# A change to a kernel

A Trainium2 kernel in Tile for eight cores. Each change is traced through the code before it is run; then its result is given, and at the end why.

## The inputs

From the reference program:

~~~python
kernel_name = 'mk_seq_preln_d1_jaxref_r8_5134b7'
~~~

The reference program's inputs, by name, type and shape, before any split over the cores:

~~~text
L0_attn_x: bfloat16 [4, 1024, 128]
L0_attn_time_decay: bfloat16 [128]
L0_attn_time_mix_k: bfloat16 [1, 1, 128]
L0_attn_time_mix_v: bfloat16 [1, 1, 128]
L0_attn_time_mix_r: bfloat16 [1, 1, 128]
L0_attn_Wk: bfloat16 [128, 128]
L0_attn_Wv: bfloat16 [128, 128]
L0_attn_Wr: bfloat16 [128, 128]
L0_attn_Wo: bfloat16 [128, 128]
L0_attn_ln_g: bfloat16 [128]
L0_attn_ln_b: bfloat16 [128]
L0_ffn_ew: bfloat16 [6, 3]
L0_ffn_act_w: bfloat16 [6]
L0_ffn_We: bfloat16 [20, 128, 128]
L0_ffn_be: bfloat16 [20, 128]
L0_ffn_Wq: bfloat16 [6, 128, 128]
L0_ffn_Wk: bfloat16 [6, 128, 128]
L0_ffn_Wv: bfloat16 [6, 128, 128]
L0_ffn_Wo: bfloat16 [6, 128, 128]
L0_ffn_ln_g: bfloat16 [128]
L0_ffn_ln_b: bfloat16 [128]
~~~

## The kernel

This version passes the check below.

~~~python
import concourse.bass as bass
import concourse.tile as tile
from concourse import mybir
from concourse.masks import make_identity
FP = mybir.dt.float32
BF = mybir.dt.bfloat16
ACT = mybir.ActivationFunctionType
ALU = mybir.AluOpType
AX = mybir.AxisListType
NN = 6
GROUPS = [list(range(8))]
def input_shard_spec():
    return {"L0_attn_x": (("core_a", "core_b"), None, None)}
def edges():
    out, lind = [], 0
    for c in range(NN):
        n = min(c + 1, 5)
        s = c - n
        out.append((lind + n - 1, lind, lind + n // 2, c - 1, s, s + n // 2))
        lind += n
    return out
def kernel(tc, ins, outs):
    nc = tc.nc
    out = outs[0]
    V, S, G, T = nc.vector, nc.scalar, nc.gpsimd, nc.tensor
    E = edges()
    pid = nc.partition_id()
    half = pid % 2
    peer = nc.s_assert_within(pid + 1 - half - half, 0, 7)
    from contextlib import ExitStack
    with ExitStack() as st:
        cp = st.enter_context(tc.tile_pool(name="const", bufs=1))
        fr = ExitStack()
        fp = fr.enter_context(tc.tile_pool(name="front", bufs=1))
        S.preload_act_table_set("natural_log_exp_and_others")
        idb = cp.tile([128, 128], BF, name="idb")
        make_identity(nc, idb[:])
        xt = cp.tile([128, 8, 128], BF, name="xt")
        xsrc = ins["L0_attn_x"][0].rearrange("(t p) f -> p t f", p=128)
        w4 = fp.tile([128, 4, 128], BF, name="w4")
        vec = fp.tile([32, 128], BF, name="vec")
        V.memset(vec[:], 0.0)
        for i in range(2):
            nc.scalar.dma_start(out=xt[:, 4 * i : 4 * i + 4, :], in_=xsrc[:, 4 * i : 4 * i + 4, :])
        for i, n in ((0, "Wk"), (2, "Wr")):
            nc.scalar.dma_start(out=w4[:, i, :], in_=ins["L0_attn_" + n][:, :])
        nc.sync.dma_start(out=vec[4:5, :], in_=ins["L0_attn_ln_g"][None, :])
        nc.sync.dma_start(out=vec[5:6, :], in_=ins["L0_attn_ln_b"][None, :])
        nc.sync.dma_start(out=vec[0:1, :], in_=ins["L0_attn_time_mix_k"][0])
        nc.sync.dma_start(out=vec[2:3, :], in_=ins["L0_attn_time_mix_r"][0])
        nc.gpsimd.dma_start(out=vec[1:2, :], in_=ins["L0_attn_time_mix_v"][0])
        nc.gpsimd.dma_start(out=w4[:, 1, :], in_=ins["L0_attn_Wv"][:, :])
        nc.gpsimd.dma_start(out=vec[3:4, :], in_=ins["L0_attn_time_decay"][None, :])
        nc.gpsimd.dma_start(out=vec[6:26, :], in_=ins["L0_ffn_be"][:, :])
        nc.gpsimd.dma_start(out=w4[:, 3, :], in_=ins["L0_attn_Wo"][:, :])
        ew_b = fp.tile([128, 18], BF, name="ew_b")
        nc.gpsimd.dma_start(out=ew_b[:], in_=ins["L0_ffn_ew"].rearrange("c k -> (c k)").partition_broadcast(128))
        aw_b = fp.tile([128, 6], BF, name="aw_b")
        nc.gpsimd.dma_start(out=aw_b[:], in_=ins["L0_ffn_act_w"][:].partition_broadcast(128))
        We = fp.tile([128, 20, 128], BF, name="We")
        Wq = fp.tile([128, NN, 128], BF, name="Wq")
        Wk = fp.tile([128, NN, 128], BF, name="Wk")
        Wv = fp.tile([128, NN, 128], BF, name="Wv")
        Wo = fp.tile([128, NN, 128], BF, name="Wo")
        WoR = fp.tile([128, NN, 2, 128], BF, name="WoR")
        G.memset(WoR[:], 0.0)
        wesrc = ins["L0_ffn_We"].rearrange("e i o -> i e o")
        nc.sync.dma_start(out=We[:, 0:3, :], in_=wesrc[:, 0:3, :])
        for t_, n in ((Wq, "Wq"), (Wk, "Wk"), (Wv, "Wv")):
            nc.sync.dma_start(out=t_[:], in_=ins["L0_ffn_" + n].rearrange("c i o -> i c o"))
        nc.sync.dma_start(out=We[:, 3:10, :], in_=wesrc[:, 3:10, :])
        nc.sync.dma_start(out=We[:, 10:20, :], in_=wesrc[:, 10:20, :])
        nc.sync.dma_start(out=Wo[:], in_=ins["L0_ffn_Wo"].rearrange("c i o -> i c o"))
        for j in range(4):
            for g in range(2):
                r0 = 64 * g + 16 * j
                nc.sync.dma_start(
                    out=WoR[32 * j : 32 * j + 16, :, g, :],
                    in_=ins["L0_ffn_Wo"][:, r0 : r0 + 16, :].rearrange("c d o -> d c o"),
                )
        gln = cp.tile([128, 128], BF, name="gln")
        nc.gpsimd.dma_start(out=gln[:], in_=ins["L0_ffn_ln_g"][:].partition_broadcast(128))
        bln = cp.tile([128, 128], BF, name="bln")
        nc.gpsimd.dma_start(out=bln[:], in_=ins["L0_ffn_ln_b"][:].partition_broadcast(128))
        kone = cp.tile([128, 4, 32], BF, name="kone")
        G.memset(kone[:], 0.0)
        G.memset(kone[0:1, :, 0:1], 1.0)
        kcol = cp.tile([128, 1], FP, name="kcol")
        V.memset(kcol[:], 0.0)
        for j in range(4):
            V.memset(kcol[32 * j : 32 * j + 1, :], 1.0)
        zT = fp.tile([128, 1025], BF, name="zT")
        V.memset(zT[:, 0:1], 0.0)
        ones1 = cp.tile([1, 128], BF, name="ones1")
        V.memset(ones1[:], 1.0)
        onesw = cp.tile([128, 512], BF, name="onesw")
        V.memset(onesw[:], 1.0)
        warmt = cp.tile([128, 512], BF, name="warmt")
        V.memset(warmt[:], 0.0)
        hT = cp.tile([128, 1024], BF, name="hT")
        x1 = cp.tile([128, 8, 128], FP, name="x1")
        x1o = cp.tile([128, 4, 128], FP, name="x1o")
        Cqk = cp.tile([128, NN, 2, 2, 128], BF, name="Cqk")
        Cv = cp.tile([128, NN, 128], BF, name="Cv")
        WoS = cp.tile([128, NN, 128], BF, name="WoS")
        WoP = cp.tile([128, NN, 2, 128], BF, name="WoP")
        WeS = cp.tile([128, NN, 128], BF, name="WeS")
        qbr = cp.tile([128, NN, 2, 128], BF, name="qbr")
        G.memset(qbr[:], 0.0)
        nb = cp.tile([128, NN], FP, name="nb")
        nbrow = cp.tile([1, 128], BF, name="nbrow")
        kaug = [[cp.tile([128, 1024], BF, name=f"ka{c}_{g}") for g in range(2)] for c in range(NN)]
        vaug = [cp.tile([128, 8, 8, 32], BF, name=f"va{c}") for c in range(NN)]
        sel = cp.tile([128, 4, 32], BF, name="sel")
        mw = [[cp.tile([128, 2, 4, 32], BF, name=f"mw{a}{g}") for g in range(2)] for a in range(2)]
        Wqa = cp.tile([128, NN, 2, 4, 32], BF, name="Wqa")
        Wka = cp.tile([128, NN, 2, 4, 32], BF, name="Wka")
        Wvs = cp.tile([128, NN, 128], BF, name="Wvs")
        WeT = cp.tile([128, 16, 128], BF, name="WeT")
        colsb = cp.tile([128, 32], BF, name="colsb")
        nbe = cp.tile([128, NN], FP, name="nbe")
        bv = cp.tile([128, NN], BF, name="bv")
        nb5 = cp.tile([128, 1], BF, name="nb5")
        used = sorted({e for r in E for e in r[:3]})
        slot_of = {e: i for i, e in enumerate(used)}
        def weT(e):
            return WeT[:, slot_of[e], :]
        with tc.tile_pool(name="fps", bufs=4, space=bass.MemoryType.PSUM) as pp, tc.tile_pool(
            name="fps1", bufs=2, space=bass.MemoryType.PSUM
        ) as pp1:
            mv1 = fp.tile([128, 8, 2], FP, name="mv1")
            rs1 = fp.tile([128, 8], FP, name="rs1")
            z = [[fp.tile([128, 128], BF, name=f"z{t}") for t in range(4 * i, 4 * i + 4)] for i in range(2)]
            ek = fp.tile([128, 1024], FP, name="ek")
            kv = fp.tile([128, 1024], FP, name="kv")
            er = fp.tile([128, 1024], FP, name="er")
            den = fp.tile([128, 1024], FP, name="den")
            num = fp.tile([128, 1024], FP, name="num")
            gg = fp.tile([128, 1024], BF, name="gg")
            h = [[fp.tile([128, 128], BF, name=f"h{t}") for t in range(4 * i, 4 * i + 4)] for i in range(2)]
            mv2 = fp.tile([128, 8, 2], FP, name="mv2")
            rs2 = fp.tile([128, 8], FP, name="rs2")
            nm1 = fp.tile([128, 8], FP, name="nm1")
            nm2 = fp.tile([128, 8], FP, name="nm2")
            eps1 = 1e-5
            cols = fp.tile([128, 32], FP, name="cols")
            tmc = fp.tile([128, 3], FP, name="tmc")
            td = fp.tile([128, 1], FP, name="td")
            wm = [[fp.tile([128, 128], BF, name=f"wm{i}{x}") for x in range(2)] for i in range(3)]
            wT = fp.tile([128, 4, 128], BF, name="wT")
            def warm(n):
                p_ = pp1.tile([128, 512], FP, name="wm_p", tag="t")
                for _ in range(n):
                    T.matmul(p_[:], warmt[:, 0:128], warmt[:], start=True, stop=True)
            def stats(src, mv, rstd, hf, k1, k0):
                stt = fp.tile([128, 4, 6], FP, name="bnst", bufs=4)
                lo = 4 * hf
                for i in range(4):
                    V.bn_stats(stt[:, i, :], src(i))
                for i in range(4):
                    V.bn_aggr(mv[:, lo + i, :], stt[:, i, :])
                V.tensor_scalar(rstd[:, lo : lo + 4], mv[:, lo : lo + 4, 1], k1, k0, op0=ALU.mult, op1=ALU.add)
                S.activation(rstd[:, lo : lo + 4], rstd[:, lo : lo + 4], ACT.Ln)
                S.activation(rstd[:, lo : lo + 4], rstd[:, lo : lo + 4], ACT.Exp, scale=-0.5)
            def normalise(dst, src, mv, rstd, nm, hf, on_act):
                lo = 4 * hf
                if on_act:
                    V.scalar_tensor_tensor(
                        nm[:, lo : lo + 4], mv[:, lo : lo + 4, 0], -1.0, rstd[:, lo : lo + 4], op0=ALU.mult, op1=ALU.mult
                    )
                for i in range(4):
                    t = lo + i
                    if i not in on_act:
                        V.tensor_scalar(
                            dst[hf][i][:], src(i), mv[:, t, 0:1], rstd[:, t : t + 1], op0=ALU.subtract, op1=ALU.mult
                        )
                    else:
                        S.activation(
                            dst[hf][i][:], src(i), ACT.Identity, bias=nm[:, t : t + 1], scale=rstd[:, t : t + 1]
                        )
            def xsl(hf):
                return lambda i: xt[:, 4 * hf + i, :]
            def zp_t(hf):
                zp = pp1.tile([128, 4, 128], BF, name="zp", tag="t")
                for i in range(4):
                    T.transpose(zp[:, i, :], z[hf][i][:], idb[:])
                return zp
            def zT_evac(hf, zp):
                S.activation(
                    zT[:, 1 + 512 * hf : 513 + 512 * hf],
                    zp[:].rearrange("p t f -> p (t f)"),
                    ACT.Identity,
                    bias=cols[:, 5:6],
                    scale=cols[:, 4:5],
                )
            ps = {}
            def kvr(hf):
                for i in (0, 2, 1):
                    p_ = ps[hf, i] = pp.tile([128, 512], FP, name="pkvr", tag="m")
                    T.matmul(p_[:], wm[i][0][:], zT[:, 1 + 512 * hf : 513 + 512 * hf], start=True, stop=False)
                    T.matmul(p_[:], wm[i][1][:], zT[:, 512 * hf : 512 + 512 * hf], start=False, stop=True)
            def half_of(hf):
                return slice(512 * hf, 512 * hf + 512)
            def exps(hf):
                sl = half_of(hf)
                S.activation(ek[:, sl], ps[hf, 0][:], ACT.Exp)
                S.activation(er[:, sl], ps[hf, 2][:], ACT.Exp, scale=-1.0)
            tdb = td[:, 0:1].to_broadcast([128, 512])
            def den_part(hf):
                sl = half_of(hf)
                init = 0.0 if hf == 0 else den[:, 511:512]
                V.tensor_tensor_scan(den[:, sl], tdb, ek[:, sl], init, op0=ALU.mult, op1=ALU.add)
                V.tensor_scalar(er[:, sl], er[:, sl], 1.0, 1e18, op0=ALU.add, op1=ALU.min)
                V.scalar_tensor_tensor(er[:, sl], den[:, sl], 1e-8, er[:, sl], op0=ALU.add, op1=ALU.mult)
                S.activation(er[:, sl], er[:, sl], ACT.Ln)
                S.activation(er[:, sl], er[:, sl], ACT.Exp, scale=-1.0)
            def num_part(hf):
                sl = half_of(hf)
                init = 0.0 if hf == 0 else num[:, 511:512]
                V.tensor_tensor(out=kv[:, sl], in0=ps[hf, 1][:], in1=ek[:, sl], op=ALU.mult)
                V.tensor_tensor_scan(num[:, sl], tdb, kv[:, sl], init, op0=ALU.mult, op1=ALU.add)
            yps = {}
            def wo_part(hf):
                sl = half_of(hf)
                V.tensor_tensor(out=gg[:, sl], in0=num[:, sl], in1=er[:, sl], op=ALU.mult)
                yp = yps[hf] = pp.tile([128, 4, 128], FP, name="yp", tag="m")
                for i in range(4):
                    t = 4 * hf + i
                    T.matmul(yp[:, i, :], idb[:], xt[:, t, :], start=True, stop=False)
                    T.matmul(yp[:, i, :], gg[:, 128 * t : 128 * t + 128], wT[:, 3, :], start=False, stop=True)
            def ysl(hf):
                return lambda i: yps[hf][:, i, :]
            def hT_part(hf):
                hp = pp1.tile([128, 4, 128], BF, name="hp", tag="t")
                for i in range(4):
                    T.transpose(hp[:, i, :], h[hf][i][:], idb[:])
                off = half * 512 if hf == 0 else 512 - half * 512
                V.tensor_copy(hT[:, bass.ds(off, 512)], hp[:].rearrange("p t f -> p (t f)"))
            ew = fp.tile([128, 6, 3], FP, name="ew")
            ewq = fp.tile([128, 6], FP, name="ewq")
            aw = fp.tile([128, 6], FP, name="aw")
            def prep_cols():
                cols_p = pp1.tile([128, 32], BF, name="cols_p", tag="t")
                T.transpose(cols_p[:], vec[:, :], idb[0:32, 0:32])
                V.tensor_copy(cols[:], cols_p[:])
                V.tensor_scalar(tmc[:], cols[:, 0:3], -1.0, 1.0, op0=ALU.mult, op1=ALU.add)
                S.activation(td[:], cols[:, 3:4], ACT.Exp)
            def prep_w():
                wT_p = pp1.tile([128, 4, 128], BF, name="wT_p", tag="t")
                for i in (0, 2, 1, 3):
                    T.transpose(wT_p[:, i, :], w4[:, i, :], idb[:])
                V.tensor_copy(wT[:], wT_p[:])
                for i in (0, 2, 1):
                    V.tensor_scalar(wm[i][0][:], wT[:, i, :], cols[:, i : i + 1], None, op0=ALU.mult)
                    V.tensor_scalar(wm[i][1][:], wT[:, i, :], tmc[:, i : i + 1], None, op0=ALU.mult)
            def scaled(c):
                for a_, w_, s_ in ((Wqa, Wq, ewq[:, c : c + 1]), (Wka, Wk, ew[:, c, 1:2])):
                    G.tensor_scalar(
                        a_[:, c].rearrange("p g j e -> p (g j) e")[:, :, 1:17],
                        w_[:, c].rearrange("p (gj d) -> p gj d", d=16),
                        s_,
                        1.0,
                        op0=ALU.mult,
                        op1=ALU.mult,
                    )
                G.tensor_scalar(Wvs[:, c, :], Wv[:, c, :], ew[:, c, 2:3], 1.0, op0=ALU.mult, op1=ALU.mult)
            def we_t(i0, n):
                wp = pp1.tile([128, 4, 128], BF, name="wp", tag="t")
                for i in range(n):
                    T.transpose(wp[:, i, :], We[:, used[i0 + i], :], idb[:])
                S.copy(WeT[:, i0 : i0 + n, :], wp[:, 0:n, :])
            def comp_qk_mm(p_, c):
                T.matmul(p_[:, 0:256], weT(E[c][0]), Wqa[:, c].rearrange("p g j e -> p (g j e)"), start=True, stop=True)
                T.matmul(p_[:, 256:512], weT(E[c][1]), Wka[:, c].rearrange("p g j e -> p (g j e)"), start=True, stop=True)
            def qb_mm(p_, c0):
                for i in range(2):
                    T.matmul(
                        p_[:, 256 * i : 256 * i + 256],
                        colsb[:, 6 + E[c0 + i][0] : 7 + E[c0 + i][0]],
                        Wqa[:, c0 + i].rearrange("p g j e -> p (g j e)"),
                        start=True,
                        stop=True,
                    )
            def cv_mm(p_, c0, n):
                for i in range(n):
                    T.matmul(
                        p_[:, 128 * i : 128 * i + 128], weT(E[c0 + i][2]), Wvs[:, c0 + i, :], start=True, stop=True
                    )
            def comp_qk(c):
                p_ = pp.tile([128, 512], FP, name="cq_p", tag="m")
                comp_qk_mm(p_, c)
                S.copy(Cqk[:, c].rearrange("p q g e -> p (q g e)"), p_[:])
            G.memset(Wqa[:], 0.0)
            G.memset(Wka[:], 0.0)
            ET = mybir.EngineType
            with tc.manual_schedule(engines={ET.PE, ET.Activation, ET.DVE}):
                warm(6)
                for hf in range(2):
                    stats(xsl(hf), mv1, rs1, hf, 1.0 + eps1, eps1 * eps1)
                prep_cols()
                normalise(z, xsl(0), mv1, rs1, nm1, 0, (1,))
                prep_w()
                zp0 = zp_t(0)
                zT_evac(0, zp0)
                normalise(z, xsl(1), mv1, rs1, nm1, 1, (1, 3))
                zp1 = zp_t(1)
                kvr(0)
                exps(0)
                zT_evac(1, zp1)
                V.tensor_copy(ew[:].rearrange("p c k -> p (c k)"), ew_b[:])
                V.tensor_scalar(ewq[:], ew[:, :, 0], 0.25, None, op0=ALU.mult)
                V.tensor_copy(aw[:], aw_b[:])
                V.tensor_copy(colsb[:], cols[:])
                den_part(0)
                num_part(0)
                kvr(1)
                exps(1)
                for c in range(NN):
                    scaled(c)
                wo_part(0)
                den_part(1)
                we_t(0, 3)
                we_t(3, 4)
                comp_qk(0)
                num_part(1)
                stats(ysl(0), mv2, rs2, 0, 1.0, 1e-5)
                wo_part(1)
                qb_p = pp.tile([1, 512], FP, name="qb_p", tag="m")
                qb_mm(qb_p, 0)
                S.copy(qbr[0:1, 0:2].rearrange("p c g e -> p (c g e)"), qb_p[:])
                normalise(h, ysl(0), mv2, rs2, nm2, 0, ())
                comp_qk(1)
                hT_part(0)
                stats(ysl(1), mv2, rs2, 1, 1.0, 1e-5)
                S.copy(x1[:, 0:4, :], yps[0][:])
                we_t(7, 4)
                comp_qk(2)
                we_t(11, 4)
                normalise(h, ysl(1), mv2, rs2, nm2, 1, ())
                warm(5)
                hT_part(1)
                S.copy(x1[:, 4:8, :], yps[1][:])
                cv_p = pp.tile([128, 512], FP, name="cv_p", tag="m")
                cv_mm(cv_p, 0, 4)
                S.copy(Cv[:, 0:4, :], cv_p[:].rearrange("p (c e) -> p c e", c=4))
            for j in range(4):
                G.tensor_copy(sel[:, j, :], idb[:, 32 * j + 16 : 32 * j + 17].to_broadcast([128, 32]))
            for a in range(2):
                for g in range(2):
                    G.memset(mw[a][g][:], 0.0)
            G.memset(vaug[0][:, :, :, 16:32].rearrange("p k h e -> p (k h) e"), 0.0)
            G.memset(vaug[0][:, :, :, 16:17].rearrange("p k h e -> p (k h) e"), 1.0)
            for c in range(NN):
                G.tensor_scalar(WoS[:, c, :], Wo[:, c, :], aw[:, c : c + 1], 1.0, op0=ALU.mult, op1=ALU.mult)
                G.tensor_scalar(
                    WoP[:, c].rearrange("p g o -> p (g o)"),
                    WoR[:, c].rearrange("p g o -> p (g o)"),
                    aw[:, c : c + 1],
                    1.0,
                    op0=ALU.mult,
                    op1=ALU.mult,
                )
                G.tensor_scalar(WeS[:, c, :], We[:, E[c][0], :], ew[:, c, 0:1], 1.0, op0=ALU.mult, op1=ALU.mult)
            for c in range(1, NN):
                G.memset(vaug[c][:, :, :, 16:32].rearrange("p k h e -> p (k h) e"), 0.0)
                G.memset(vaug[c][:, :, :, 16:17].rearrange("p k h e -> p (k h) e"), 1.0)
            G.tensor_copy(x1o[:], x1[:, bass.ds(half * 4, 4), :])
            for c in range(NN):
                G.tensor_scalar(
                    nbe[:, c : c + 1], cols[:, 6 + E[c][0] : 7 + E[c][0]], ew[:, c, 0:1], 1.0, op0=ALU.mult, op1=ALU.mult
                )
        fr.close()
        wk = st.enter_context(tc.tile_pool(name="work", bufs=2, reuse_waits="tile"))
        natp = st.enter_context(tc.tile_pool(name="natp", bufs=2, space=bass.MemoryType.PSUM, reuse_waits="tile"))
        stp = st.enter_context(tc.tile_pool(name="stp", bufs=3, space=bass.MemoryType.PSUM, reuse_waits="tile"))
        cxp = st.enter_context(tc.tile_pool(name="cxp", bufs=1, space=bass.MemoryType.PSUM, reuse_waits="tile"))
        own = {(-1, a): hT[:, 256 * a : 256 * a + 256] for a in range(2)}
        oth = {(-1, a): hT[:, 512 + 256 * a : 768 + 256 * a] for a in range(2)}
        for c in range(NN - 1):
            for a in range(2):
                own[c, a] = cp.tile([128, 256], BF, name=f"own{c}{a}")[:]
                if c < 3:
                    oth[c, a] = cp.tile([128, 256], BF, name=f"oth{c}{a}")[:]
        def src(n, q):
            return own[n, q] if q < 2 else oth[n, q - 2]
        cb = cxp.tile([128, 2, 256], FP, name="cb")
        qa, qm, pts, cns, rds, cts = {}, {}, {}, {}, {}, {}
        def cmm(o, w, m, start, stop):
            n = o.shape[0]
            for r in range(0, n, 32):
                e = min(n, r + 32)
                T.matmul(o[r:e], w[:, r:e], m, start=start, stop=stop)
        def make_k(c, g, b, with_box=False):
            box = []
            def pe():
                p_ = stp.tile([128, 512], FP, name="kp", tag="sp")
                box.append(p_)
                cmm(p_[:], Cqk[:, c, 1, g, :], hT[:, 512 * b : 512 * b + 512], start=True, stop=True)
            return (pe, lambda: S.add(kaug[c][g][:, 512 * b : 512 * b + 512], box[0][:], kcol[:, 0:1])) + (
                (box,) if with_box else ()
            )
        def evac(dve, o, i):
            if not dve:
                return lambda: S.copy(o, i())
            def f():
                V.tensor_copy(o, i())
            f.dve = True
            return f
        def make_kq(c, g, q, dve=False):
            box = []
            def pe():
                p_ = stp.tile([128, 256], FP, name="kp", tag="sp")
                box.append(p_)
                cmm(p_[:], kone[:].rearrange("p j e -> p (j e)"), onesw[:, 0:256], start=True, stop=False)
                cmm(p_[:], Cqk[:, c, 1, g, :], src(E[c][4], q), start=False, stop=True)
            return pe, evac(dve, kaug[c][g][:, 256 * q : 256 * q + 256], lambda: box[0][:])
        def make_v(c, qs, dve=False):
            n = E[c][5]
            box = []
            def pe():
                p_ = stp.tile([128, len(qs), 2, 128], FP, name="vp", tag="sp")
                box.append(p_)
                for x, q in enumerate(qs):
                    for i in range(2):
                        cmm(
                            p_[:, x, i, :], src(n, q)[:, 128 * i : 128 * i + 128], Cv[:, c, :], start=True, stop=True
                        )
            return pe, evac(
                dve,
                vaug[c][:, 2 * qs[0] : 2 * qs[0] + 2 * len(qs), :, 0:16],
                lambda: box[0][:].rearrange("p x t (h d) -> p (x t) h d", d=16),
            )
        def make_q(c, a, gs=(0, 1), with_box=False):
            box = []
            def pe():
                if 0 in gs:
                    qa[c, a] = wk.tile([128, 2, 256], BF, name="qa", bufs=4)
                p_ = stp.tile([128, len(gs), 256], FP, name="qp", tag="sp")
                box.append(p_)
                for i, g in enumerate(gs):
                    cmm(p_[:, i, :], qbr[:, c, g, :], onesw[:, 0:256], start=True, stop=False)
                    cmm(p_[:, i, :], Cqk[:, c, 0, g, :], own[c - 1, a], start=False, stop=True)
            return (pe, lambda: S.copy(qa[c, a][:, gs[0] : gs[-1] + 1, :], box[0][:])) + ((box,) if with_box else ())
        def late_qk(c):
            box = []
            def pe():
                p_ = stp.tile([128, 512], FP, name="lq", tag="sp")
                box.append(p_)
                comp_qk_mm(p_, c)
            return pe, lambda: S.copy(Cqk[:, c].rearrange("p q g e -> p (q g e)"), box[0][:])
        def late_v():
            box = []
            def pe():
                p_ = stp.tile([128, 256], FP, name="lv", tag="sp")
                box.append(p_)
                cv_mm(p_, 4, 2)
            return pe, lambda: S.copy(Cv[:, 4:6, :], box[0][:].rearrange("p (c e) -> p c e", c=2))
        def late_bv():
            box = []
            def pe():
                p_ = stp.tile([128, 8], FP, name="lbv", tag="sp")
                box.append(p_)
                for c in range(NN):
                    ev = E[c][2]
                    cmm(p_[:, c : c + 1], Wvs[:, c, :], colsb[:, 6 + ev : 7 + ev], start=True, stop=True)
            return pe, lambda: S.copy(bv[:], box[0][:, 0:NN])
        def late_nb():
            box = []
            def pe():
                p_ = stp.tile([128, 8], FP, name="lnb", tag="sp")
                box.append(p_)
                for c in range(NN):
                    cmm(p_[:, c : c + 1], WoS[:, c, :], bv[:, c : c + 1], start=True, stop=True)
            def act():
                V.tensor_tensor(out=nb[:], in0=box[0][:, 0:NN], in1=nbe[:], op=ALU.add)
                V.tensor_copy(nb5[:], nb[:, 5:6])
            act.dve = True
            return pe, act
        def late_row():
            box = []
            def pe():
                p_ = stp.tile([1, 128], FP, name="lrow", tag="sp")
                box.append(p_)
                cmm(p_[:], nb5[:], idb[:], start=True, stop=True)
            return pe, lambda: S.copy(nbrow[:], box[0][:])
        def late_qb(c0):
            box = []
            def pe():
                p_ = stp.tile([1, 512], FP, name="lb", tag="sp")
                box.append(p_)
                qb_mm(p_, c0)
            return pe, lambda: S.copy(qbr[0:1, c0 : c0 + 2].rearrange("p c g e -> p (c g e)"), box[0][:])
        def make_qm(c, a, g):
            box = []
            def pe():
                qm[c, a, g] = wk.tile([128, 256], BF, name="qm", bufs=3)
                p_ = stp.tile([128, 256], FP, name="q2", tag="sp")
                box.append(p_)
                cmm(p_[:], qbr[:, c, g, :], onesw[:, 0:256], start=True, stop=False)
                cmm(p_[:], Cqk[:, c, 0, g, :], own[c - 1, a], start=False, stop=False)
                for t in range(2):
                    cmm(
                        p_[:, 128 * t : 128 * t + 128],
                        mw[a][g][:, t].rearrange("p j e -> p (j e)"),
                        idb[:],
                        start=False,
                        stop=(t == 1),
                    )
            return pe, lambda: S.copy(qm[c, a, g][:], box[0][:])
        pmx = {}
        def nat_parts(c, a, g, u, pad):
            pr, t, kh = u // 4, (u // 2) % 2, u % 2
            if u == 0:
                pmx[c, a, g] = wk.tile([128, 2, 2, 4], FP, name="pm", bufs=3)
            pm = pmx[c, a, g]
            ns = natp.tile([128, 2, 512], FP, name="ns")
            def mm(i):
                left = pad if i == 0 else 0
                while left > 0:
                    n = min(512, left)
                    T.matmul(ns[0:32, 0, 0:n], idb[:, 0:32], hT[:, 0:n], start=True, stop=True)
                    left -= n
                rows = slice(64 * pr + 32 * i, 64 * pr + 32 * i + 32)
                T.matmul(
                    ns[:, i, :],
                    qa[c, a][rows, g, 128 * t : 128 * t + 128],
                    kaug[c][g][rows, 512 * kh : 512 * kh + 512],
                    start=True,
                    stop=True,
                )
            def red():
                V.tensor_reduce(pm[:, kh, t, 2 * pr : 2 * pr + 2], ns[:], axis=AX.X, op=ALU.max, negate=True)
                if u == 7:
                    V.tensor_tensor(out=mw[a][g][:, :, :, 0], in0=pm[:, 0], in1=pm[:, 1], op=ALU.min)
            return [lambda: mm(0), lambda: mm(1)], red
        EXP_ORDER = ((1, 0), (1, 1), (0, 0), (0, 1), (0, 2), (0, 3), (1, 2), (1, 3))
        def exp_parts(c, a, g, ue):
            pr, kc = EXP_ORDER[ue]
            mms, exps = [], []
            for i in range(2):
                hd = 4 * g + 2 * pr + i
                if kc == 0:
                    pts[c, a, hd] = wk.tile([128, 8, 256], BF, name="pt", bufs=12)
                pt = pts[c, a, hd]
                sp = stp.tile([128, 2, 256], FP, name="sp", tag="sp")
                rows = slice(64 * pr + 32 * i, 64 * pr + 32 * i + 32)
                k0 = 2 * kc
                for x in range(2):
                    def mm(sp=sp, x=x, rows=rows, kt=k0 + x):
                        T.matmul(
                            sp[:, x, :],
                            kaug[c][g][rows, 128 * kt : 128 * kt + 128],
                            qm[c, a, g][rows, :],
                            start=True,
                            stop=True,
                        )
                    mms.append(mm)
                exps.append(lambda sp=sp, pt=pt, k0=k0: S.activation(pt[:, k0 : k0 + 2, :], sp[:], ACT.Exp))
            return mms, exps
        begun = set()
        def ctx(c, a, g, pr, kc, last):
            for kt in (2 * kc, 2 * kc + 1):
                for i in range(2):
                    j = 2 * pr + i
                    hd = 4 * g + j
                    T.matmul(
                        cb[32 * j : 32 * j + 32, g, :],
                        vaug[c][:, kt, hd, :],
                        pts[c, a, hd][:, kt, :],
                        start=(c, a, hd) not in begun,
                        stop=last and kt % 2 == 1,
                    )
                    begun.add((c, a, hd))
        def post0(c, a, g):
            def act():
                cns[c, a, g] = wk.tile([128, 256], BF, name="cn", bufs=4)
                S.copy(cns[c, a, g][:], cb[:, g, :])
            return None, act
        def post1(c, a, g):
            box = []
            def pe():
                p_ = stp.tile([128, 256], FP, name="dn", tag="sp")
                box.append(p_)
                cmm(p_[:], sel[:].rearrange("p j e -> p (j e)"), cns[c, a, g][:], start=True, stop=True)
            def act():
                ld = wk.tile([128, 256], FP, name="ld")
                rd = rds[c, a, g] = wk.tile([128, 256], BF, name="rd")
                S.activation(ld[:], box[0][:], ACT.Ln)
                S.activation(rd[:], ld[:], ACT.Exp, scale=-1.0)
            return pe, act
        def post2(c, a, g):
            cts[c, a, g] = wk.tile([128, 256], BF, name="ct", bufs=4)
            (G if c < NN - 1 else V).tensor_tensor(out=cts[c, a, g][:], in0=cns[c, a, g][:], in1=rds[c, a, g][:], op=ALU.mult)
        def post3(c, a):
            box = []
            def pe():
                np_ = stp.tile([128, 256], FP, name="np_", tag="sp")
                box.append(np_)
                cmm(np_[:], WeS[:, c, :], own[c - 1, a], start=True, stop=False)
                for g in range(2):
                    cmm(np_[:], WoP[:, c, g, :], cts[c, a, g][:], start=False, stop=(g == 1))
            def act():
                S.add(own[c, a], box[0][:], nb[:, c : c + 1])
                if c < 3:
                    exchange(c, a)
            return pe, act
        def finish(c, a):
            ct = [cts[c, a, g] for g in range(2)]
            np_ = stp.tile([128, 2, 128], FP, name="nf", tag="sp")
            for t in range(2):
                T.matmul(np_[:, t, :], ones1[0:1, :], nbrow[0:1, :], start=True, stop=False)
                T.matmul(np_[:, t, :], own[c - 1, a][:, 128 * t : 128 * t + 128], WeS[:, c, :], start=False, stop=False)
                for g in range(2):
                    T.matmul(
                        np_[:, t, :], ct[g][:, 128 * t : 128 * t + 128], WoP[:, c, g, :], start=False, stop=(g == 1)
                    )
            stt = wk.tile([128, 2, 6], FP, name="fst")
            mv = wk.tile([128, 2, 2], FP, name="fmv")
            rs = wk.tile([128, 2], FP, name="frs")
            for t in range(2):
                V.bn_stats(stt[:, t, :], np_[:, t, :])
                V.bn_aggr(mv[:, t, :], stt[:, t, :])
            V.tensor_scalar(rs[:], mv[:, :, 1], 1e-6, None, op0=ALU.add)
            S.activation(rs[:], rs[:], ACT.Ln)
            S.activation(rs[:], rs[:], ACT.Exp, scale=-0.5)
            y = wk.tile([128, 2, 128], FP, name="fy")
            for t in range(2):
                V.tensor_scalar(
                    y[:, t, :], np_[:, t, :], mv[:, t, 0:1], rs[:, t : t + 1], op0=ALU.subtract, op1=ALU.mult
                )
            V.tensor_tensor(out=y[:], in0=y[:], in1=gln[:].unsqueeze(1).to_broadcast([128, 2, 128]), op=ALU.mult)
            V.tensor_tensor(out=y[:], in0=y[:], in1=bln[:].unsqueeze(1).to_broadcast([128, 2, 128]), op=ALU.add)
            fin = wk.tile([128, 2, 128], BF, name="fin")
            V.tensor_tensor(out=fin[:], in0=y[:], in1=x1o[:, 2 * a : 2 * a + 2, :], op=ALU.add)
            every = cp.tile([128, 8, 256], BF, name=f"ev{a}")
            with tc.collective(replica_groups=GROUPS, shared_outs=[every[:]], sems=1) as cc:
                (recv,) = cc.sems
                cc.remote_dma_broadcast_einops(
                    every[:], fin[:].rearrange("p t f -> p (t f)"), remote_sem=recv, repeat="R p f -> S p R f"
                )
                cc.wait_inc(recv, 16, acquire=[every[:]])
            dst = out.rearrange("b (h a t p) f -> a p (b h) t f", h=2, a=2, t=2)[a]
            for t in range(2):
                nc.sync.dma_start(out=dst[:, :, t], in_=every[:, :, 128 * t : 128 * t + 128])
        def exchange(c, a):
            rx = wk.tile([128, 8, 256], BF, name="rx", bufs=2)
            with tc.collective(replica_groups=GROUPS, shared_outs=[rx[:]], sems=1) as cc:
                (recv,) = cc.sems
                cc.remote_dma_broadcast_einops(rx[:], own[c, a], remote_sem=recv, repeat="R p f -> S p R f")
                cc.wait_inc(recv, 16, acquire=[rx[:]])
            G.tensor_copy(oth[c, a], rx[:, bass.ds(peer, 1), :].rearrange("p r f -> p (r f)"))
        phases = [(c, a, g) for c in range(NN) for a in range(2) for g in range(2)]
        NP = len(phases)
        LAG = 10
        steps = {}
        dves = {}
        cjobs = []
        def at(s, u, f, *args):
            steps.setdefault(8 * s + u, []).append((f, args))
        def kjobs(c):
            return [(make_k, c, g, b) for g in range(2) for b in range(2)]
        fill = [(make_k, 0, 1, 0), (make_k, 0, 1, 1), (make_v, 0, (0, 1)), (make_v, 0, (2, 3)), (make_q, 0, 1)]
        fill += kjobs(1) + [(late_qb, 2), (late_qk, 3), (late_v,)]
        for u, f in zip((0, 1, 2, 3, 4, 5, 5, 6, 6, 7, 7, 9), fill):
            at(0, u, *f)
        for u, f in zip((12, 14, 15), [(late_qk, 4), (late_qk, 5), (late_qb, 4)]):
            at(0, u, *f)
        kq = [(make_kq, c, g, q) for c in (2, 3, 4, 5) for g in range(2) for q in range(4)]
        for u, f in zip(
            (20, 22, 25, 33, 36, 37, 38, 39, 49, 52, 53, 54, 71, 73, 81, 84, 85, 86, 87, 89, 103, 105, 113, 116, 129, 132, 133, 134, 135, 137, 145, 148), kq
        ):
            at(0, u, *f, u % 8 in (4, 6))
        at(2, 5, late_bv)
        at(2, 7, late_nb)
        at(3, 1, late_row)
        vtick = {}
        for tk, c, qs in (
            (34, 1, (0,)),
            (41, 1, (2,)),
            (47, 1, (1,)),
            (55, 1, (3,)),
            *((t, 2, (i,)) for i, t in enumerate((65, 68, 69, 70))),
            *((t, 3, (i,)) for i, t in enumerate((97, 100, 101, 102))),
            *((t, 4, (i,)) for i, t in enumerate((117, 118, 119, 120))),
            *((t, 5, (i,)) for i, t in enumerate((149, 150, 151, 153))),
        ):
            at(0, tk, make_v, c, qs, c > 1 and tk % 8 in (4, 6))
            for q in qs:
                vtick[c, q] = tk
        for p in range(NP):
            at(p + 1, 0, make_qm, *phases[p])
        ET = mybir.EngineType
        with tc.manual_schedule(engines={ET.PE, ET.Activation, ET.DVE}):
            first = [f(*args, True) for f, *args in [(make_k, 0, 0, 0), (make_k, 0, 0, 1), (make_q, 0, 0, (0, 1))]]
            for f in first:
                f[0]()
            V.tensor_scalar(kaug[0][0][:, 0:512], first[0][2][0][:], kcol[:, 0:1], None, op0=ALU.add)
            first[1][1]()
            V.tensor_copy(qa[0, 0][:], first[2][2][0][:])
            for i in range(2):
                ns = natp.tile([128, 2, 512], FP, name="ns")
                T.matmul(ns[:, 0, :], warmt[:, 0:128], warmt[:], start=True, stop=True)
            tick = 0
            while True:
                s, u = divmod(tick, 8)
                e = tick - LAG
                if e >= 8 * NP and not cjobs and not any(k >= tick for k in list(steps) + list(dves)):
                    break
                mine = [f(*args) for f, args in steps.pop(tick, [])]
                live = 0 <= e < 8 * NP
                burst = 4 if 55 <= tick < 60 else 2
                nctx = min(burst, sum(1 for x in cjobs if x[0] <= tick))
                if tick < 16:
                    pad = max(0, 1100 - 512 * sum(1 for x in mine if x[0]))
                else:
                    pad = max(0, 1000 - 512 * nctx - 400 * sum(1 for x in mine if x[0]))
                nm, red = nat_parts(*phases[s], u, pad) if s < NP else ([], None)
                em, ex = exp_parts(*phases[e // 8], e % 8) if live else ([], [])
                for o in (nm[0:1], em[0:1], nm[1:2], em[1:2]):
                    for f in o:
                        f()
                for f in em[2:4]:
                    f()
                n = 0
                while n < burst and cjobs and cjobs[0][0] <= tick:
                    cjobs.pop(0)[1]()
                    n += 1
                for pe, act in mine:
                    if pe:
                        pe()
                for f in ex:
                    f()
                for pe, act in mine:
                    if act and not getattr(act, "dve", False):
                        act()
                for f in dves.pop(tick, []):
                    f()
                if red:
                    red()
                for pe, act in mine:
                    if getattr(act, "dve", False):
                        act()
                if live:
                    c, a, g = phases[e // 8]
                    pr, kc = EXP_ORDER[e % 8]
                    rt = max(tick + 2 - (e % 8 == 7), vtick.get((c, 3 if (c, a, g) == (1, 0, 1) else kc), 0) + 1)
                    last = kc == 3
                    cjobs.append((rt, lambda c=c, a=a, g=g, pr=pr, kc=kc, last=last: ctx(c, a, g, pr, kc, last)))
                    cjobs.sort(key=lambda x: x[0])
                    if e % 8 == 7:
                        t0 = rt
                        at(0, t0, post0, c, a, g)
                        at(0, t0 + 1, post1, c, a, g)
                        dves.setdefault(t0 + 2, []).append(lambda c=c, a=a, g=g: post2(c, a, g))
                        if g == 1:
                            if c < NN - 1:
                                at(0, t0 + 3, post3, c, a)
                                for g_ in range(2):
                                    at(0, t0 + 4 + g_, make_q, c + 1, a, (g_,))
                            else:
                                dves.setdefault(t0 + 2, []).append(lambda c=c, a=a: finish(c, a))
                tick += 1
~~~

## The check

Each version is built for the chip and then run in the instruction-level simulator with its race detector on. The run must end, and the outputs must be finite and agree with the reference within bounds. A version can fail by a data race, a semaphore race, a deadlock, NaN or inf, wrong values, a read of memory that it has not written, or a refusal by the build. The simulator fills memory that was never written with NaN and refuses most reads of bytes that still belong to an earlier tile. Tile gives a tile its slot at its first write; tiles of one tag take their slots in the order in which the code first writes them, while other ready work may be reordered; a deadlock over slots is found when the kernel is built.

## Change 1, to the kernel above

~~~diff
--- before.py
+++ after.py
@@ -575,6 +575,7 @@
             def act():
                 cns[c, a, g] = wk.tile([128, 256], BF, name="cn", bufs=4)
                 S.copy(cns[c, a, g][:], cb[:, g, :])
+            act.soon = True
             return None, act
         def post1(c, a, g):
             box = []
@@ -582,12 +583,14 @@
                 p_ = stp.tile([128, 256], FP, name="dn", tag="sp")
                 box.append(p_)
                 cmm(p_[:], sel[:].rearrange("p j e -> p (j e)"), cns[c, a, g][:], start=True, stop=True)
-            def act():
+            def ln():
                 ld = wk.tile([128, 256], FP, name="ld")
+                box.append(ld)
+                S.activation(ld[:], box[0][:], ACT.Ln)
+            def inv():
                 rd = rds[c, a, g] = wk.tile([128, 256], BF, name="rd")
-                S.activation(ld[:], box[0][:], ACT.Ln)
-                S.activation(rd[:], ld[:], ACT.Exp, scale=-1.0)
-            return pe, act
+                S.activation(rd[:], box[1][:], ACT.Exp, scale=-1.0)
+            return pe, (ln, inv)
         def post2(c, a, g):
             cts[c, a, g] = wk.tile([128, 256], BF, name="ct", bufs=4)
             (G if c < NN - 1 else V).tensor_tensor(out=cts[c, a, g][:], in0=cns[c, a, g][:], in1=rds[c, a, g][:], op=ALU.mult)
@@ -669,7 +672,7 @@
         for u, f in zip(
             (20, 22, 25, 33, 36, 37, 38, 39, 49, 52, 53, 54, 71, 73, 81, 84, 85, 86, 87, 89, 103, 105, 113, 116, 129, 132, 133, 134, 135, 137, 145, 148), kq
         ):
-            at(0, u, *f, u % 8 in (4, 6))
+            at(0, u, *f)
         at(2, 5, late_bv)
         at(2, 7, late_nb)
         at(3, 1, late_row)
@@ -684,7 +687,7 @@
             *((t, 4, (i,)) for i, t in enumerate((117, 118, 119, 120))),
             *((t, 5, (i,)) for i, t in enumerate((149, 150, 151, 153))),
         ):
-            at(0, tk, make_v, c, qs, c > 1 and tk % 8 in (4, 6))
+            at(0, tk, make_v, c, qs)
             for q in qs:
                 vtick[c, q] = tk
         for p in range(NP):
@@ -700,11 +703,11 @@
             for i in range(2):
                 ns = natp.tile([128, 2, 512], FP, name="ns")
                 T.matmul(ns[:, 0, :], warmt[:, 0:128], warmt[:], start=True, stop=True)
-            tick = 0
+            tick, late = 0, []
             while True:
                 s, u = divmod(tick, 8)
                 e = tick - LAG
-                if e >= 8 * NP and not cjobs and not any(k >= tick for k in list(steps) + list(dves)):
+                if e >= 8 * NP and not cjobs and not late and not any(k >= tick for k in list(steps) + list(dves)):
                     break
                 mine = [f(*args) for f, args in steps.pop(tick, [])]
                 live = 0 <= e < 8 * NP
@@ -713,14 +716,12 @@
                 if tick < 16:
                     pad = max(0, 1100 - 512 * sum(1 for x in mine if x[0]))
                 else:
-                    pad = max(0, 1000 - 512 * nctx - 400 * sum(1 for x in mine if x[0]))
+                    pad = max(0, 1100 - 512 * nctx - 400 * sum(1 for x in mine if x[0]))
                 nm, red = nat_parts(*phases[s], u, pad) if s < NP else ([], None)
                 em, ex = exp_parts(*phases[e // 8], e % 8) if live else ([], [])
-                for o in (nm[0:1], em[0:1], nm[1:2], em[1:2]):
-                    for f in o:
-                        f()
-                for f in em[2:4]:
+                for f in nm + em[0:2] + ex[0:1] + late + em[2:4] + ex[1:2]:
                     f()
+                late = []
                 n = 0
                 while n < burst and cjobs and cjobs[0][0] <= tick:
                     cjobs.pop(0)[1]()
@@ -728,11 +729,16 @@
                 for pe, act in mine:
                     if pe:
                         pe()
-                for f in ex:
-                    f()
                 for pe, act in mine:
-                    if act and not getattr(act, "dve", False):
+                    if act and getattr(act, "dve", False):
+                        continue
+                    if type(act) is tuple:
+                        act[0]()
+                        late.append(act[1])
+                    elif act and (tick < 10 or getattr(act, "soon", False)):
                         act()
+                    elif act:
+                        late.append(act)
                 for f in dves.pop(tick, []):
                     f()
                 if red:
~~~

### Trace

1. Hunks in order.
   - `post0`: sets `act.soon = True`; it touches `cn` and `cb`.
   - `post1`: splits its act into the tuple `(ln, inv)`; `ld` now travels in `box[1]`, and `rd` is made in `inv`.
   - kq and v job lists: the DVE flag is dropped, so `evac` gives `S.copy`. Buffers are `kaug`, `vaug` and tag `sp`.
   - Loop head: adds the `late` list and a break test on it.
   - Pad: 1000 becomes 1100 from tick 16 on, writing `ns[0:32, 0, 0:n]`.
   - Issue order: `nm + em[0:2] + ex[0:1] + late + em[2:4] + ex[1:2]`, then ctx, then the PE parts of `mine`.
   - Acts: before tick 10 or when `soon`, at once; a tuple runs `ln` now and `inv` next tick; others wait for the next tick. Jobs marked `dve` stay after `red`.

2. Python shapes. Is a tuple act handled everywhere? `getattr(act, "dve", False)` on a tuple or on None gives False, and `type(act) is tuple` precedes the truth test. `pe` appends `p_` as `box[0]` and `ln` appends `ld` as `box[1]` before `inv` reads it. `nm`, `em`, `ex` and `late` are all lists. `make_kq` and `make_v` default to `dve=False`. Only `late_nb` remains a DVE act. This holds together.

3. Slots of tag `sp`, bufs=3. Could held `mine` tiles take all three slots when the next tick's first exp tile A' is written? `late`, which frees them, stands after `ex[0]`, and `ex[0]` needs A'. Three held tiles would be a cycle, so every tick from 10 on needs a count.
   - qm: 16, 24, ..., 192.
   - kq: 20, 22, 25, 33, 36–39, 49, 52–54, 71, 73, 81, 84–87, 89, 103, 105, 113, 116, 129, 132–135, 137, 145, 148.
   - v: 34, 41, 47, 55, 65, 68–70, 97, 100–102, 117–120, 149–151, 153.
   - Others: `late_qk` 12 and 14, `late_qb` 15, `late_bv` 21, `late_row` 25.
   - Phase p ends its exps at tick 8p+17, so t0 = 8p+18, and for odd p below 20 post3 is at 8p+21: 29, 45, 61, 77, 93, 109, 125, 141, 157, 173. make_q follows at +1 and +2: 30/31, 46/47, 62/63 and so on.
   - Phase 4 is the exception: `vtick[1, 3]` is 55, so t0 = 56, with post1 at 57. Phase 5 has t0 = 58.

4. Coincidences: tick 25 (kq and `late_row`), tick 47 (make_q and v), tick 120 (qm and v). Each holds two. Tick 56 has qm and post0, and post0 has no PE tile. post1 is at 8k+3 or 57, and its `ln` reads the PSUM tile in the same tick, so nothing of it is held. The maximum is two.

5. Tick 25 by hand. After tick 24, A24 had slot 0, B24 slot 1, qm slot 2. A25 takes 0 (`ex[0]` of 24 read it). `late` evacuates qm. B25 takes 1, freed by `ex[1]` of 24. kq takes 0 after A25's Exp, `late_row` takes 2 after the qm copy. A26 takes 1 after B25's Exp. B26 takes 1 again after A26's Exp, and `late` then frees 0 and 2. Every slot wait points to an instruction already issued in code. The build should find no cycle. Below tick 10 acts run in their own tick with at most two tiles, and no exps are live.

6. Delayed writes against readers: qm. `make_qm` for phase p sits at 8(p+1), with its copy at 8p+9. The first exp of phase p is at 8p+10. For p=0 the tick is 8, so the copy is immediate. Written first.

7. qa. make_q after odd p is issued at 8p+22 and 8p+23, with copies at 8p+23 and 8p+24. Phase (c+1,a,0) is index p+3, whose nat starts at 8p+24. At that tick `nm` precedes `late`; is group 1 read too early? That nat reads `qa[c, a][rows, g, ...]` with g=0, copied at 8p+23. Group 1 starts at 8p+32. For p=5: copies at 63 and 64, nat at 64 and 72. No stale or unwritten read.

8. own and oth. post3(0,0) is at 29, its write at 30 inside `late`; make_q(1,0) PE runs in `mine` at 30, later in code. post3(0,1) is at 45, written at 46; make_v for q=1 is at 47. The `oth` exchanges are coded at 30 and 46, and their readers make_v q=2 and q=3 at 41 and 55. c=3 v (97) reads own/oth[1], written at 62 and 78. c=5 v (149) reads node 2, whose last write is at 110.

9. vaug and kaug. A v copy lands at vtick+1 within `late`; ctx has rt at least vtick+1, and `cjobs` are popped after `late`. Phase 4 kc=1: rt 48, copy at 48. kc=3: rt 56, copy at 56. Phase 0's v jobs at 2 and 3 are immediate. kaug: c=2 g0 ends 34, nat at 64; c=3 g1 ends 85, nat at 104; c=4 g0 ends 90, nat at 128; c=5 ends 149, nat at 160.

10. Small late jobs. `bv` is copied at 22 and read by `late_nb` at 23. `nb` is written at 23 and first used outside that act by `post3`'s `S.add` at 30. `Cqk[4]` is at 13, `Cqk[5]` at 15, `qbr` 4–5 at 16, all long before use.

11. Normaliser. At t0 the last ctx precedes post0's `S.copy`, which `soon` keeps in its tick. post1 PE and `ln` are at t0+1, `inv` at t0+2 within `late`, then `dves` runs post2, whose dictionary read of `rds[c,a,g]` is already set. `ld` (bufs 2) lives one tick. Ln and Exp are covered by the natural-log/exp set.

12. cb. ctx order and bursts do not depend on pad or `late`, so the `start` flags in the one cb bank and post0's place after each ctx are unchanged.

13. ns and pad. 1100 gives pieces 512, 512, 76, within `hT[:, 0:n]` and the bank; the real `start=True` matmul then overwrites. PSUM stays 4+3+1 = 8 banks. ns slots wait for `red` two ticks back, already issued. In c=5 the V post2 waits for `inv`, which needs PE work behind an older `red` only: tick 180 needs `red` of 178.

14. Engine rules and end. ScalarE reads PSUM and writes bf16 SBUF in the moved evacuations, which is legal. Cross-engine ordering comes from tracked dependencies. `finish` at 188 and 204 writes its `nf` tile and consumes it in place, with no other held tile in those ticks. The last post1 is at 203, `inv` at 204, post2 and `finish` at 204; pending `dves` and `late` keep the loop alive.

15. Weighing. No fault found. The riskiest change is the delayed release of `sp` slots; it closes because no tick holds three tiles. The next tightest is qa at 8p+24, closed by the g slice. The forecast is that the version passes.

Verdict before the run: it passes the check (chance of passing: 90 in 100).

### Result

The version passed the check.

## Why change 1 passed

A near version read memory that it had not written, or went out of bounds:

~~~text
concourse.bass_interp.WorkerFailure: Worker process crashed during simulation: 1 (exit code 1), 2 (exit code 1), 3 (exit code 1), 4 (exit code 1), 5 (exit code 1), 6 (exit code 1), 7 (exit code 1), 8 (exit code 1)
Worker 1 raised RuntimeError: Attempt to read data for sbuf tensor own00_600 (id: 112) accessed memory that's uninitialized
(The other workers' errors are in this exception's `raised`, and on stderr.)
~~~

From that version to this one:

~~~diff
--- before.py
+++ after.py
@@ -720,9 +720,7 @@
                 nm, red = nat_parts(*phases[s], u, pad) if s < NP else ([], None)
                 em, ex = exp_parts(*phases[e // 8], e % 8) if live else ([], [])
-                for o in (nm, em[0:2]):
-                    for f in o:
-                        f()
-                for f in em[2:4]:
+                for f in nm + em[0:2] + ex[0:1] + late + em[2:4] + ex[1:2]:
                     f()
+                late = []
                 n = 0
                 while n < burst and cjobs and cjobs[0][0] <= tick:
@@ -732,7 +730,4 @@
                     if pe:
                         pe()
-                for f in ex[0:1] + late + ex[1:2]:
-                    f()
-                late = []
                 for pe, act in mine:
                     if act and getattr(act, "dve", False):
~~~

The easiest place to break is `post3`, whose act writes `own[c, a]` and is now put off by one tick, while `make_q` of the next node is set for the very next tick. For phase (0,0,1), t0 is 26. `post3` therefore runs at tick 29, and its `S.add(own[c, a], ...)` waits in `late` until tick 30. `make_q(1, 0, (0,))` is also at tick 30, and its PE part reads `own[c - 1, a]`.

The order holds because `nm + em[0:2] + ex[0:1] + late + em[2:4] + ex[1:2]` flushes `late` before the `pe()` calls of `mine`. The write comes first in code, so Tile makes the matmul wait for it. The rule comes from the code and the check: a read coded before the first write gets no such dependency, and the simulator refuses most reads of unwritten bytes, this matmul's among them.

In the near version, `for f in ex[0:1] + late + ex[1:2]` stood after the loop over `pe()`. At tick 30 the matmul on `own[0, 0]` was coded before its write. The message names tensor `own00_600` as uninitialized. It does not name the reading instruction; `make_q` at tick 30 is the likely one, being the first reader in the code.

The same placement also covers V tiles written at `vtick` + 1, because `cjobs` are popped after the flush.

The trace in hindsight. The forecast was right. Step 8 decided it: the write of `own[0, 0]` lands at tick 30 inside `late`, ahead of the PE part of `make_q` at tick 30. Step 9 closes the same risk for `vaug`, with the copy and the ctx both at 48 and again at 56. Step 15 ranked the delayed `sp` slots as the riskiest place, whereas the near version broke at the order of step 8. The pass shows that the build found no deadlock over slots, which agrees with steps 3 to 5; the count of at most two held tiles itself comes from the job lists in the code. The order on a chip was not run.

To carry over. When a software-pipelined loop defers evacuations by a tick, list each deferred write whose reader is scheduled on the next tick, and check that the flush stands before that reader in code.
